# A change to a kernel

A Trainium2 kernel in raw Bass. Each change is traced through the code before it is run; then its result is given, and at the end why.

## The inputs

From the reference program:

~~~python
kernel_name = 'mk_conv_seq_d2_conv_nhwc768_r4_295d19'
~~~

The reference program's inputs, by name, type and shape:

~~~text
x: float32 [1, 48, 48, 192]
L0_conv_qkv_w: float32 [192, 576]
L0_conv_qkv_b: float32 [576]
L0_conv_proj_w: float32 [192, 192]
L0_conv_proj_b: float32 [192]
L0_conv_rel_pos_h: float32 [95, 16]
L0_conv_rel_pos_w: float32 [95, 16]
L0_conv_ln1_g: float32 [192]
L0_conv_ln1_b: float32 [192]
L0_conv_ln2_g: float32 [192]
L0_conv_ln2_b: float32 [192]
L0_conv_mlp_w1: float32 [192, 768]
L0_conv_mlp_b1: float32 [768]
L0_conv_mlp_w2: float32 [768, 192]
L0_conv_mlp_b2: float32 [192]
L1_conv_g1: float32 [192]
L1_conv_be1: float32 [192]
L1_conv_g2: float32 [192]
L1_conv_be2: float32 [192]
L1_conv_w1: float32 [8, 24, 24, 2]
L1_conv_b1: float32 [8, 24, 2]
L1_conv_w2: float32 [8, 24, 24, 2]
L1_conv_b2: float32 [8, 24, 2]
L1_conv_fc1_w: float32 [192, 768]
L1_conv_fc1_b: float32 [768]
L1_conv_fc2_w: float32 [768, 192]
L1_conv_fc2_b: float32 [192]
~~~

## The kernel

This version passes the check below. Parts that the changes do not touch are left out, as marked.

~~~python
from contextlib import ExitStack
import concourse.bass as bass
from concourse import mybir
F32 = mybir.dt.float32
F16 = mybir.dt.float16
ALU = mybir.AluOpType
ACT = mybir.ActivationFunctionType
AX = mybir.AxisListType.X
ds = bass.ds
S = 48
N = S * S
C = 192
# ... lines 13 to 16 left out
T = 96
NT = N // T
CT = 4
NC = NT // CT
CW = CT * T
HID = 4 * C
HM = HID // 128
KT = N // 128
QW = 2 * CW
NQ = N // QW
# ... lines 27 to 46 left out
WS = 256.0
# ... lines 48 to 50 left out
def wait_used(eng, sem, count):
    if not (isinstance(count, int) and count <= 0):
        eng.wait_ge(sem, count)
def norm_chunk(dve, nc, src, stats, mv, rstd, dst, sem, n, dst_free, beside_root=lambda: None):
    dve.nop(nofuse=True)
    for t in range(CT):
        ins = nc.vector.bn_stats(stats[:, t, :], src[:, t, :])
# ... lines 58 to 60 left out
    for t in range(CT):
        ins = nc.vector.bn_aggr(mv[:, t, :], stats[:, t, :])
    ins.then_inc(sem["mean"], 1)
    dve.wait_ge(sem["mean"], n + 1)
    nc.vector.tensor_scalar(rstd[:, 0, :], mv[:, :, 1], EPS, None, ALU.add).then_inc(sem["var"], 1)
# ... lines 66 to 68 left out
    for t in range(CT):
        ins = nc.vector.tensor_scalar(dst[:, t, :], src[:, t, :], mv[:, t, 0:1], rstd[:, 1, t:t + 1],
                                      ALU.subtract, ALU.mult)
    ins.then_inc(sem["out"], 1)
def norm_root(pool, nc, rstd, sem, n):
    pool.wait_ge(sem["var"], n + 1)
    nc.gpsimd.tensor_tensor(rstd[:, 1, :], rstd[:, 0, :], rstd[:, 2, :], ALU.pow).then_inc(sem["rstd"], 1)
def build(nc, d, out):
    ctx = ExitStack()
    with ctx:
        def sb(name, shape, dt=F32, where=ctx):
            return where.enter_context(nc.sbuf_tensor(name, shape, dt))
        def sem(name):
            return ctx.enter_context(nc.semaphore(name))
        def norm_sems(name):
            return {k: sem(f"{name}_{k}") for k in ("stats", "mean", "var", "rstd", "out")}
        kq_d = nc.dram_tensor("kq_d", (2, 2, C, N), F16).ap()
        qw_d = nc.dram_tensor("qw_d", (2, C, N), F16).ap()
# ... lines 87 to 95 stand in the diff
        w_proj = sb("w_proj", [C2 + 1, 2, C])
        w_up = [sb("w_up0", [C2, 2, 2, HID], F16)]
        w_dn = [sb("w_dn0", [128, 2, HM, C], F16)]
# ... lines 99 to 105 stand in the diff
        dft_w = sb("dft_w", [T, 4 * KF])
        idft_w = sb("idft_w", [4 * KF, T])
        dft_h = sb("dft_h", [2 * S, 2, 2 * S])
        f_w = sb("f_w", [C2, 2, 2, 2, C2])
        f_wn = sb("f_wn", [C2, 2, C2])
        f_b1 = sb("f_b1", [C2, 2, 2])
        f_b2 = sb("f_b2", [2 * S, C])
        with ExitStack() as r:
            qc0, kc0 = (sb(n, [128, N], F16, r) for n in ("qc0", "kc0"))
        xin = sb("xin", [T, CT, C])
        xh2 = [sb(f"xh{i}", [T, CT, C]) for i in range(2)]
        stats = sb("stats", [T, CT, 6])
        mv = sb("mv", [T, CT, 2])
        rstd = sb("rstd", [T, 3, CT])
        khlw = sb("khlw", [C2, 2, 2, 2, CW], F16)
        mx_p = sb("mx_p", [128, KT, MP])
        mx = sb("mx", [128, KT])
        mneg = sb("mneg", [GT, 128], F16)
        rden = sb("rden", [T, 2 * CT])
        half_of = sb("half_of", [2 * S, 2])
        with ExitStack() as r:
            rel = [sb(f"rel{i}", [2 * S, S, S], F32, r) for i in range(2)]
            rel_hi = [sb(f"rel_hi{i}", [2 * S, S, S], F16, r) for i in range(2)]
            xnt = [sb(f"xnt{i}", [C2 + 1, 2, CW], F32, r) for i in range(2)]
            xnk = [sb(f"xnk{i}", [C2 + 1, 2, CW], F32, r) for i in range(2)]
            xin2 = [xin, sb("xin1", [T, CT, C], F32, r)]
        with ExitStack() as r:
            stage = [[sb(f"stage_{part}{i}", [2 * S, H3, N], F16, r) for part in ("hi", "lo")] for i in range(2)]
        with ExitStack() as r:
            x1 = sb("x1", [T, NT, C], F32, r)
            xnt_all = sb("xnt_all", [C2, NC, 2, 2, CW], F16, r)
            r3 = sb("r3", [T, NT, C], F32, r)
        ka = sb("ka", [128, 2, N], F16)
        qv = sb("qv", [128, 2, NV, QW], F16)
        qc1, kc1 = (sb(n, [128, N], F16) for n in ("qc1", "kc1"))
        qc, kc = (qc0, qc1), (kc0, kc1)
        spare = sb("spare", [128, 2 * N], F16)
        with ExitStack() as r:
            q96 = [sb(f"q96_{k}", [2 * S, 2, H3, N], F16, r) for k in ("h", "w")]
            stat = [sb(f"stat{i}", [2 * S, S, 2 * S], F16, r) for i in range(2)]
        with ExitStack() as r:
            v_ext = sb("v_ext", [128, 2, KT, 32], F32, r)
            prob = sb("prob", [128, 4, QW], F32, r)
            o_sb = sb("o_sb", [128, 2, CW], F32, r)
            w_up_f = [sb(f"w_up_f{i}", [C2, 2, HID], F32, r) for i in range(2)]
            w_dn_f = [sb(f"w_dn_f{i}", [128, HM, C], F32, r) for i in range(2)]
        with ExitStack() as r:
            hid_f = sb("hid_f", [128, HM, CW], F32, r)
        f_x = sb("f_x", [C2, 2, KG, 2, S])
        f_a = sb("f_a", [C2, 2, KG, 2, S])
        f_r = sb("f_r", [C2, 2, KG, 2, S])
        f_y = sb("f_y", [2 * S, KG, C])
        f_c = sb("f_c", [2 * S, KG, C])
        f_o = sb("f_o", [2 * S, KG, C])
        f_u = sb("f_u", [2 * S, KG, C])
        h1 = sb("h1", [T, CT, C])
        hid = sb("hid", [128, HM, 2, CW], F16)
        u_sb = sb("u_sb", [4 * KF, CT, C])
        w_up.append(sb("w_up1", [C2, 2, 2, HID], F16))
        w_dn.append(sb("w_dn1", [128, 2, HM, C], F16))
        xnt_f = sb("xnt_f", [C2, 2, CW])
        y_sb = sb("y_sb", [T, CT, C])
        f_in = sb("f_in", [2 * S, 2, KG, C])
        at_t = sb("at_t", [C2 + 1, 2, CW])
        ps = ctx.enter_context(nc.psum_tensor("ps", [128, 8, 512], F32))
# ... lines 171 to 203 left out
        op_ps = sem("op_ps")
        op_hi = sem("op_hi")
        op_lo = sem("op_lo")
# ... lines 207 to 235 left out
        up0 = {k: sem(f"mlp0_{k}") for k in ("up_ps", "act", "hi", "lo", "dn_ps", "sum")}
        up1 = {k: sem(f"mlp1_{k}") for k in ("up_ps", "act", "hi", "lo", "dn_ps", "sum")}
        ln3 = norm_sems("ln3")
        h1_mul = sem("h1_mul")
        h1_ok = sem("h1_ok")
        r3_ok = sem("r3_ok")
        fw_ps = sem("fw_ps")
        u_ok = sem("u_ok")
        u_out = sem("u_out")
        f_in_ok = [sem("f_in0"), sem("f_in1")]
        fh_ps = sem("fh_ps")
        fx_ok = sem("fx_ok")
        f1_ps = sem("f1_ps")
        fa_ok = sem("fa_ok")
        fr_ok = sem("fr_ok")
        f2_ps = sem("f2_ps")
        fy_ok = sem("fy_ok")
        fc_ok = sem("fc_ok")
        fo_ok = sem("fo_ok")
        fi_ps = sem("fi_ps")
        fu_ok = sem("fu_ok")
        fu_out = sem("fu_out")
        u2_in = sem("u2_in")
# ... lines 259 to 271 stand in the diff
            eng.dma_start(dst, src, allow_slow_non_contiguous=True).then_inc(consts, 16)
            NCONST[0] += 16
        def load_weights(eng):
            load(eng, w_proj[C2:C2 + 1, 1, :], d["L0_conv_proj_b"].rearrange("(o c) -> o c", o=1))
            load(eng, w_proj[0:C2, :, :], d["L0_conv_proj_w"].rearrange("(k p) n -> p k n", p=C2))
            for i, bu in enumerate(("L0_conv_mlp_b1", "L1_conv_fc1_b")):
                load(eng, b_up[i][:, :], d[bu].rearrange("(m p) -> p m", p=128))
            load(eng, gain[1][:, :], d["L0_conv_ln2_g"].rearrange("(k p) -> p k", p=C2))
            load(eng, shift[1][:, :], d["L0_conv_ln2_b"].rearrange("(k p) -> p k", p=C2))
# ... lines 281 to 287 stand in the diff
            load(eng, dft_h[:, :, :], d["c_dft_h"])
            load(eng, f_b1[:, :, :].rearrange("p r k -> p (r k)"), d["f_b1"].rearrange("r (k p) -> p (r k)", p=C2))
            for r in range(2):
                load(eng, f_b2[r * S:(r + 1) * S, :], d["f_b2"][r:r + 1, :].to_broadcast([S, C]))
        def load_filters(eng, layer):
            eng.wait_ge(fw_zero, 1)
            for b in range(NB):
                p0 = (b % 4) * BS
                load(eng, f_w[p0:p0 + BS, layer, b // 4, :, p0:p0 + BS],
                     d["f_w"][layer, :, b].rearrange("r k o -> k r o"))
        def wait_consts(eng):
            eng.wait_ge(consts, ALL_CONSTS)
        ALL_CONSTS = 16 * (2 + 4 + 2 + 4 + 3 + 1 + 2 + 2 * NB)
        assert GU * 6 == 2 * GS * 5
        GROUP_K = LEAD % 5 + 5
        STORES = (16 * 4, 16 * 2)
        def units(first, last):
# ... lines 305 to 316 left out
        def chunk_of(x, c):
            return x[:, ds(c, 1), :, :, :].rearrange("p o k l t -> p (o k) l t")
# ... lines 319 to 324 left out
        before = [("max", 0, k) for k in range(GU)] + [("max", 1, k) for k in range(LEAD)]
# ... lines 326 to 342 left out
        assert U_HEAD % RING == 0 and MW * (MP - 1) < N <= MW * MP <= 512 * MP
# ... lines 344 to 354 left out
        def _(sp):
            def load_x(c):
                wait_used(sp, ln1["out"], c - 1)
                sp.dma_start(xin2[c % 2][:, :, :], x_t[:, c * CT:(c + 1) * CT, :]).then_inc(x_in[c % 2], 16)
            def load_q96(k, c2):
                cols = slice(2 * c2 * CW, 2 * (c2 + 1) * CW)
                for r, part in enumerate((0, 1, 0)):
                    src = (kq_d[1, part], qw_d[part])[k][:, cols].rearrange("(x m) t -> m x t", m=2 * HD)
# ... lines 363 to 374 left out
            def load_table(i):
                table = (d["c_rel_h"], d["c_rel_w"])[i]
                sp.dma_start(rel[i][:, :, :].rearrange("p x y -> p (x y)"),
                             table[0:HD].rearrange("c x y -> c (x y)").unsqueeze(0)
                             .to_broadcast([6, HD, S * S])).then_inc(rel_in[i], 16)
# ... lines 380 to 387 left out
            sp.dma_start(mask[:, :], d["c_mask"][0:2 * HD, :].unsqueeze(0).to_broadcast([3, 2 * HD, 3]))\
              .then_inc(mask_in, 16)
            for c in range(NC):
# ... lines 391 to 395 left out
                for i in (2, 3, 0, 1):
                    dst = kq_d[i // 2, :, (i % 2) * C2:(i % 2 + 1) * C2, c * CW:(c + 1) * CW]
# ... lines 398 to 402 left out
                for i in range(2):
                    dst = qw_d[:, i * C2:(i + 1) * C2, c * CW:(c + 1) * CW]
# ... lines 405 to 410 left out
            def load_c(n, p, step=None):
                parts = [(qc[p][0:HD, :], kq_d[1, 0:1, ds(n * HD, HD), :]),
                         (kc[p][0:HD, :], kq_d[0, 0:1, ds(n * HD, HD), :])]
                for ab in range(2):
                    parts.append((qc[p][HD + ab * S:HD + (ab + 1) * S, :], rel_d[ab, ds(n, 1), :, 0, :]))
# ... lines 416 to 419 left out
            def load_k(n, p, step=None):
                for r, part in enumerate((0, 0, 1)):
                    if step is not None:
                        sp.wait_ge(s_ps, step + r)
                    sp.dma_start(ka[r * HD:(r + 1) * HD, p, :],
                                 kq_d[0, part:part + 1, ds(n * HD, HD), :].rearrange("o p t -> (o p) t"))\
                      .then_inc(k_in[p], 16)
            def load_qv(n, q, b, step=None):
                def rows(ab, i):
                    return rel_d[ab, ds(n, 1), i * R3:(i + 1) * R3, :, q * QW:(q + 1) * QW]\
                        .rearrange("o r h t -> (r h) o t").to_broadcast([2 * R3, 3, QW])
                v3 = qv[:, b, :, :].rearrange("p (i j) t -> p i j t", j=3)
                parts = [(qv[r * HD:(r + 1) * HD, b, :, :],
                          kq_d[1, part:part + 1, ds(n * HD, HD), q * QW:(q + 1) * QW]
                          .rearrange("o p t -> p o t").to_broadcast([HD, NV, QW]))
                         for r, part in enumerate((0, 1, 0))]
                for i in range(3):
                    r = 3 * HD
                    parts.append((v3[r:r + 2 * R3, i, :, :], rows(0, i)))
                    r += 2 * R3
                    parts.append((v3[r:r + 2 * R3, :, i, :], rows(1, i)))
# ... lines 441 to 444 left out
            def m_through_dram(n, p, q, count):
# ... lines 446 to 449 left out
                sp.dma_start(qv[QR:QR + 1, b, :, :],
                             m_d[b:b + 1, :].unsqueeze(1).to_broadcast([1, NV, QW])).then_inc(qv_in[b], 16)
# ... lines 452 to 488 left out
            for half in range(2):
                sp.wait_ge(op_lo, (half + 1) * OT // 2)
                store_rel(0, slice(half * N // 2, (half + 1) * N // 2))
            sp.wait_ge(op_lo, 2 * OT)
            store_rel(1, slice(0, N))
            sp.wait_ge(op_lo, 2 * OT + OT // 2)
            store_rel(2, slice(0, N // 2))
# ... lines 496 to 501 left out
            store_rel(2, slice(N // 2, N))
# ... lines 503 to 507 left out
            store_rel(3, slice(0, N))
# ... lines 509 to 513 left out
            def load_mlp(i, step):
                up, dn = (("L0_conv_mlp_w1", "L0_conv_mlp_w2"), ("L1_conv_fc1_w", "L1_conv_fc2_w"))[i]
                sp.wait_ge(s_ps, step)
                sp.dma_start(w_up_f[i][:, :, :], d[up].rearrange("(k p) n -> p k n", p=C2)).then_inc(w_mlp_in, 16)
# ... lines 518 to 526 left out
            def load_xr(c):
                wait_used(sp, x1_ok, c)
                sp.dma_start(xin[:, :, :], x_t[:, ds(c * CT, CT), :]).then_inc(xr_in, 16)
            u1_t = u1_d.rearrange("(t a) r k c -> (a r k) t c", a=2)
            u2_t = u2_d.rearrange("(t a) r k c -> (a r k) t c", a=2)
            def store_u1(c):
                sp.wait_ge(u_ok, c + 1)
                sp.dma_start(u1_t[:, ds(c * CT, CT), :], u_sb[:, :, :]).then_inc(u_out, 16)
            def block0(c, more):
                if more:
# ... lines 537 to 543 left out
            def f_load(g):
                for r in range(2):
                    sp.dma_start(f_in[r * S:(r + 1) * S, g % 2, :, :],
                                 u1_d[:, r, ds(g * KG, KG), :]).then_inc(f_in_ok[g % 2], 16)
            def f_store(g):
                sp.wait_ge(fu_ok, g + 1)
                for r in range(2):
                    sp.dma_start(u2_d[:, r, ds(g * KG, KG), :],
                                 f_u[r * S:(r + 1) * S, :, :]).then_inc(fu_out, 16)
            f_load(0)
            f_load(1)
            for g in range(G):
                if g + 2 < G:
                    sp.wait_ge(fh_ps, g + 1)
                    f_load(g + 2)
                f_store(g)
            sp.wait_ge(fu_out, 32 * G)
            def load_u2(c):
                wait_used(sp, iw_ps, c)
# ... lines 563 to 575 stand in the diff
        @block.gpsimd
        def _(pool):
            nc.gpsimd.memset(rstd[:, 2, :], -0.5).then_inc(exponent, 1)
            pool.wait_ge(exponent, 1)
            for i in range(2):
                nc.gpsimd.memset(xnk[i][C2:C2 + 1, :, :], 1.0)
                ins = nc.gpsimd.memset(xnt[i][C2:C2 + 1, :, :], 1.0)
            ins.then_inc(ones_row, 1)
            pool.wait_ge(ones_row, 1)
            nc.gpsimd.memset(f_w[:, :, :, :, :], 0.0).then_inc(fw_zero, 1)
            def columns_first(c):
                wait_used(pool, kqw_out[c % 2], 32 * (c // 2))
                for i in range(2):
                    pool.wait_ge(kq_lo, 4 * c + 3 + i)
                    nc.gpsimd.tensor_copy(khlw[:, c % 2, i, :, :].rearrange("p l (w h) -> p l w h", w=S),
                                          khl[:, c % 2, 2 + i, :, :].rearrange("p l (h w) -> p l w h", w=S))\
                      .then_inc(qw_ok, 1)
# ... lines 593 to 599 left out
            nc.gpsimd.tensor_scalar(half_of[:, 0:1], mask[:, 0:1], -1.0, 1.0, ALU.mult, ALU.add).then_inc(halves, 1)
# ... lines 601 to 611 left out
            def copy_v(n, p):
                nc.gpsimd.tensor_copy(v_ext[:, p, :, 0:HD],
                                      v_all[:, ds(n, 1), :, :].rearrange("p o j c -> p (o j) c")).then_inc(v_in, 1)
# ... lines 615 to 617 left out
            for w in w_up_f + w_dn_f:
                nc.gpsimd.tensor_scalar(w[:, :, :], w[:, :, :], WS, None, ALU.mult).then_inc(w_scaled, 1)
            pool.wait_ge(w_scaled, 4)
            for i in range(2):
                for f, hi in ((w_up_f[i], w_up[i][:, :, 0, :]), (w_dn_f[i], w_dn[i][:, 0, :, :])):
                    nc.gpsimd.tensor_copy(hi, f[:, :, :]).then_inc(w_hi, 1)
            pool.wait_ge(w_hi, 4)
            for i in range(2):
                for f, hi, lo in ((w_up_f[i], w_up[i][:, :, 0, :], w_up[i][:, :, 1, :]),
                                  (w_dn_f[i], w_dn[i][:, 0, :, :], w_dn[i][:, 1, :, :])):
                    nc.gpsimd.tensor_tensor(lo, f[:, :, :], hi, ALU.subtract).then_inc(w_pair, 1)
            for i in range(1, NH // 2):
                for p in range(2):
                    pool.wait_ge(pv_ps, (2 * i + p - 1) * PAIRS)
                    copy_v(2 * i + p, p)
            wait_consts(pool)
            def lo_of_hidden(c, sems, tiles=range(HM)):
                for m in tiles:
                    pool.wait_ge(sems["hi"], c * HM + m + 1)
                    nc.gpsimd.tensor_tensor(hid[:, m, 1, :], hid_f[:, m, :], hid[:, m, 0, :],
                                            ALU.subtract).then_inc(sems["lo"], 1)
# ... lines 639 to 645 stand in the diff
                if more:
                    norm_root(pool, nc, rstd, ln2, c + 1)
                    bias_into(c + 1, 0, ln2, x1b_ok)
                if not is_at(c, 0):
                    skip(c - 1)
                norm_root(pool, nc, rstd, ln3, c)
            def skip(c):
                pool.wait_ge(h1_ok, c + 1)
                nc.gpsimd.tensor_tensor(r3[:, ds(c * CT, CT), :], h1[:, :, :], y_sb[:, :, :],
                                        ALU.add).then_inc(r3_ok, 1)
            norm_root(pool, nc, rstd, ln2, 0)
# ... lines 657 to 669 stand in the diff
            act.wait_ge(exponent, 1)
            nc.scalar.activation(f_wn[:, 0, 0:CT], rstd[:, 2, :], ACT.Copy)
            act.wait_ge(first_in, FIRST)
            nc.scalar.activation(w_qkv[0:C2, :, C:2 * C], w_qkv[0:C2, :, C:2 * C], ACT.Copy, scale=SCALE)
            nc.scalar.activation(w_qkv[C2:C2 + 1, 1, C:2 * C], w_qkv[C2:C2 + 1, 1, C:2 * C], ACT.Copy,
                                 scale=SCALE).then_inc(wk_ok, 1)
            def in_key_order(x):
                return x.rearrange("p (j a b) -> p a j b", j=3, b=R3)
            def gain_bias(c):
                act.wait_ge(t1_ps, c + 1)
                wait_used(act, v_ps, c - 1)
                for k in range(2):
                    nc.scalar.activation(xnt[c % 2][0:C2, k, :], ps[0:C2, k, 0:CW], ACT.Identity,
                                         bias=shift[0][:, k:k + 1], scale=gain[0][:, k:k + 1])
                    nc.scalar.activation(in_key_order(xnk[c % 2][0:C2, k, :]),
                                         ps[0:C2, k, 0:CW].rearrange("p (a j b) -> p a j b", j=3, b=R3),
# ... lines 686 to 696 left out
            for c in range(NC):
# ... lines 698 to 706 left out
                for i in range(4):
                    act.wait_ge(kq_ps, 4 * c + i + 1)
                    nc.scalar.activation(khl[:, c % 2, i, 0, :], ps[0:C2, 2 + i, 0:CW], ACT.Copy).then_inc(kq_hi, 1)
# ... lines 710 to 718 left out
            def attn_transposed(c, bank=4):
                act.wait_ge(at_ps, c + 1)
                wait_used(act, pr_ps, c)
                nc.scalar.activation(at_t[0:C2, :, :], ps[0:C2, bank:bank + 2, 0:CW], ACT.Copy).then_inc(att_ok, 1)
            def norm_transposed(c, i, ps_sem, done, bank=4):
                act.wait_ge(ps_sem, c + 1)
                wait_used(act, x_lo, c + i * NC)
                for k in range(2):
                    nc.scalar.activation(xnt_f[:, k, :], ps[0:C2, bank + k, 0:CW], ACT.Identity,
# ... lines 728 to 731 left out
            def period(n, p):
                for s in range(STEPS):
# ... lines 734 to 736 left out
                    nc.scalar.activation(prob[:, s4(p, s), :].rearrange("p (a b) -> p a b", a=2),
                                         ps[:, 3 + 2 * (s % 2):5 + 2 * (s % 2), 0:CW],
# ... lines 739 to 748 left out
            def out_group(n, p, q):
# ... lines 750 to 757 left out
                nc.scalar.activation(o_sb[:, par, :], ps[:, 7, 0:CW], ACT.Copy).then_inc(o_ok, 1)
# ... lines 759 to 768 left out
            def gelus(c, i, sems, between):
                wait_used(act, sems["lo"], c * HM)
                def hi(m):
                    act.wait_ge(sems["act"], c * HM + m + 1)
                    nc.scalar.activation(hid[:, m, 0, :], hid_f[:, m, :], ACT.Copy).then_inc(sems["hi"], 1)
                for m in range(HM):
# ... lines 775 to 777 left out
                    nc.scalar.activation(hid_f[:, m, :], ps[:, m % 2, 0:CW], ACT.Gelu,
                                         bias=b_up[i][:, m:m + 1], scale=1 / WS).then_inc(sems["act"], 1)
                    if m == 1:
                        wait_used(act, sems["dn_ps"], c)
# ... lines 782 to 789 left out
            def block0(c, more):
                gelus(c, 0, up0, lambda: attn_transposed(c + 1) if more else None)
                if more:
# ... lines 793 to 824 left out
            def block1(c, more):
                gelus(c, 1, up1, lambda: None)
                if more:
# ... lines 828 to 831 left out
        def _(pe):
            def mm(o, l, r, start=True, stop=True):
                return nc.tensor.matmul(o, l, r, start=start, stop=stop)
# ... lines 835 to 839 left out
            def stay_awake(count, bank, x):
                for _ in range(count):
                    mm(ps[:, bank, 0:CW], x[:, 0:128], x[:, 0:CW])
            def transposes(src, bank):
                for k in range(2):
                    for t in range(CT):
# ... lines 846 to 856 left out
            for c in range(NC):
# ... lines 858 to 860 left out
                for i in range(4):
# ... lines 862 to 864 left out
                    mm(ps[0:C2, 2 + i, 0:CW], w_qkv[0:C2, 0, col:col + C2], xn[0:C2, 0, :], stop=False)
                    mm(ps[0:C2, 2 + i, 0:CW], w_qkv[:, 1, col:col + C2], xn[:, 1, :],
# ... lines 867 to 869 left out
                for j in range(3):
                    o = ps[:, 6 + j // 2, (j % 2) * C:(j % 2 + 1) * C]
                    mm(o, xk[0:C2, 0, j * 128:(j + 1) * 128], w_qkv[0:C2, 0, 2 * C:3 * C], stop=False)
                    ins = mm(o, xk[:, 1, j * 128:(j + 1) * 128], w_qkv[:, 1, 2 * C:3 * C], start=False)
# ... lines 874 to 877 left out
            def op_tile(s, i):
# ... lines 879 to 881 left out
                for j in range(OR):
# ... lines 883 to 889 left out
                    ins = mm(o, stat[s % 2][:, r, :], x)
# ... lines 891 to 900 left out
            def ring_unit(n, p, unit, count, slot):
# ... lines 902 to 911 left out
                if kind == "max":
                    qt, w = q * GT + k // MP, k % MP * MW
                    end = min(w + MW, N)
# ... lines 915 to 920 left out
                else:
                    pe.wait_ge(o_ok, n * NQ + group + 1)
                    for t in range(CT):
# ... lines 924 to 929 left out
            def attn_transposed(c, bank=4):
# ... lines 931 to 933 left out
                transposes(attn[:, c * CT:(c + 1) * CT, :], bank).then_inc(at_ps, 1)
            def project(c, bank=6):
                pe.wait_ge(att_ok, c + 1)
                for t in range(CT):
                    for k in range(2):
                        ins = mm(ps[0:T, bank + t // 2, (t % 2) * C:(t % 2 + 1) * C],
# ... lines 940 to 951 left out
            def scores(n, p, s, j):
# ... lines 953 to 958 left out
                ins = mm_quarters(3 + 2 * (s % 2) + j, CW, ka[0:QR + 1, p, k0:k0 + 128],
                                  qv[0:QR + 1, (p + q) % 2, v, j * CW:(j + 1) * CW])
                if j == 1:
                    ins.then_inc(s_ps, 1)
            def values(n, p, s):
# ... lines 964 to 967 left out
                for e in range(2):
                    for j in range(2):
                        r = 32 * (2 * e + j)
                        ins = nc.tensor.matmul(ps[r:r + 32, 7, 0:CW], v_ext[:, p, (s + e) % GS, :],
                                               prob[:, s4(p, s + e), j * CW:(j + 1) * CW],
# ... lines 973 to 1018 left out
            def up(c, i, sems, before_tile):
                x = chunk_of(xnt_all, c)
                def hi_products(m):
                    wait_used(pe, sems["act"], c * HM + m - 1 if m > 1 or not is_at(c, 0) else 0)
                    for k in range(2):
                        for part in range(2):
                            mm(ps[:, m % 2, 0:CW], w_up[i][:, k, part, m * 128:(m + 1) * 128], x[:, k, 0, :],
                               start=(k == 0 and part == 0), stop=False)
                def lo_products(m):
                    for k in range(2):
                        ins = mm(ps[:, m % 2, 0:CW], w_up[i][:, k, 0, m * 128:(m + 1) * 128], x[:, k, 1, :],
                                 start=False, stop=(k == 1))
                    ins.then_inc(sems["up_ps"], 1)
                pe.wait_ge(x_hi, i * NC + c + 1)
                hi_products(0)
                hi_products(1)
                pe.wait_ge(x_lo, i * NC + c + 1)
                lo_products(0)
                lo_products(1)
                for m in range(2, HM):
                    if m in before_tile:
                        before_tile[m]()
# ... lines 1041 to 1058 stand in the diff
                    for t in (0, 2):
                        hi_products(t, tiles)
                pe.wait_ge(sems["lo"], (c + 1) * HM)
# ... lines 1062 to 1068 stand in the diff
            def dft(c):
                pe.wait_ge(h1_ok, c + 1)
                for j in range(2):
                    ins = mm(ps[0:4 * KF, 6 + j, 0:2 * C], dft_w[:, :],
                             h1[:, 2 * j:2 * j + 2, :].rearrange("p t c -> p (t c)"))
                ins.then_inc(fw_ps, 1)
            def block0(c, more):
                def project_next():
                    if is_at(c, 0):
                        ring_unit(NH - 1, 1, ("out", NQ - 1, 0), U_ALL - 1, FREE_BANK)
                    wait_used(pe, u_ok, c - 1)
                    project(c + 1)
                up(c, 0, up0, {2: lambda: attn_transposed(c + 1), 4: project_next} if more else {})
                if is_at(c, 0):
                    pe.wait_ge(unit_ok, U_ALL)
                down(c, 0, up0, lambda: norm_transposed(c + 1, ln2, t2_ps) if more else None)
                if c > 0:
                    if more:
# ... lines 1087 to 1093 left out
            stay_awake(34, 4, hid[:, 0, 0, :])
            dft(NC - 1)
            stay_awake(44, 4, hid[:, 0, 0, :])
            def transform(g):
                pe.wait_ge(f_in_ok[g % 2], 32 * (g // 2 + 1))
                wait_used(pe, fx_ok, g)
                for k in range(2):
                    for f in range(KG):
                        ins = mm(ps[0:C2, k, f * 2 * S:(f + 1) * 2 * S], f_in[:, g % 2, f, k * C2:(k + 1) * C2],
                                 dft_h[:, 0, :])
                ins.then_inc(fh_ps, 1)
            def layer1(g):
                pe.wait_ge(fx_ok, g + 1)
                wait_used(pe, fa_ok, g)
                for k in range(2):
                    for r in range(2):
                        o = ps[0:C2, 2 + k, r * KG * S:(r + 1) * KG * S].rearrange("p (k h) -> p k h", h=S)
                        w_r, w_i = f_w[:, 0, k, 0, :], f_w[:, 0, k, 1, :]
                        mm(o, w_r, f_x[:, k, :, r, :], stop=False)
                        ins = mm(o, f_wn[:, k, :] if r == 0 else w_i, f_x[:, k, :, 1 - r, :], start=False)
                ins.then_inc(f1_ps, 1)
            def layer2(g):
                pe.wait_ge(fr_ok, g + 1)
                wait_used(pe, fu_ok, g)
                for f in range(KG):
                    for k in range(2):
                        o = ps[0:2 * S, 4 + f // 2, (f % 2) * C + k * C2:(f % 2) * C + (k + 1) * C2]
                        mm(o, f_a[:, k, f, :, :].rearrange("p r h -> p (r h)"), f_w[:, 1, k, 0, :], stop=False)
                        ins = mm(o, f_r[:, k, f, :, :].rearrange("p r h -> p (r h)"), f_w[:, 1, k, 1, :],
                                 start=False)
                ins.then_inc(f2_ps, 1)
            def inverse(g):
                pe.wait_ge(fo_ok, g + 1)
                for j in range(-(-KG // 2)):
                    w = min(2, KG - 2 * j)
                    ins = mm(ps[0:2 * S, 4 + j, 0:w * C], dft_h[:, 1, :],
# ... lines 1130 to 1132 left out
            pe.wait_ge(up0["sum"], NC)
            pe.wait_ge(u_ok, NC)
            transform(0)
            for g in range(G):
                layer1(g)
                if g > 0:
                    inverse(g - 1)
                if g + 1 < G:
                    transform(g + 1)
                layer2(g)
            stay_awake(14, 3, hid[:, 0, 0, :])
            inverse(G - 1)
            stay_awake(42, 3, hid[:, 0, 0, :])
            def inverse_w(c):
                pe.wait_ge(u2_in, 16 * (c + 1))
                wait_used(pe, x3_ok, c)
                for j in range(2):
                    ins = mm(ps[0:T, 6 + j, 0:2 * C], idft_w[:, :],
# ... lines 1151 to 1157 stand in the diff
            stay_awake(30, 3, hid[:, 0, 0, :])
            norm_transposed(0, ln4, t4_ps)
            stay_awake(8, 3, hid[:, 0, 0, :])
            chunks(block1)
        @block.vector
        def _(dve):
            def norm1(c):
                dve.wait_ge(x_in[c % 2], 16 * (c // 2 + 1))
                norm_chunk(dve, nc, xin2[c % 2], stats, mv, rstd, xh2[c % 2], ln1, c,
                           lambda: wait_used(dve, t1_ps, c - 1))
            norm1(0)
            norm1(1)
            def table_parts(i):
                dve.wait_ge(rel_h16, i + 1)
                dve.wait_ge(halves, 1)
                nc.vector.scalar_tensor_tensor(out=rel_hi[i][:, :, :], in0=rel_hi[i][:, :, :],
                                               scalar=mask[:, 2:3], in1=rel[i][:, :, :],
                                               op0=ALU.mult, op1=ALU.add).then_inc(rel_pair, 1)
            for c in range(NC):
# ... lines 1177 to 1180 left out
                for i in range(4):
                    dve.wait_ge(kq_hi, 4 * c + i + 1)
                    lo, hi, x = khl[:, c % 2, i, 1, :], khl[:, c % 2, i, 0, :], ps[0:C2, 2 + i, 0:CW]
                    nc.vector.tensor_tensor(lo, x, hi, ALU.subtract).then_inc(kq_lo, 1)
                dve.wait_ge(v_ps, c + 1)
                for j in range(3):
                    nc.vector.tensor_copy(v_all[:, :, ds(c * 3 + j, 1), :].rearrange("p n o c -> p n (o c)"),
# ... lines 1188 to 1204 left out
            def projected(c, bank=6, beside_root=lambda: None):
                dve.wait_ge(pr_ps, c + 1)
                dve.wait_ge(xr_in, 16 * (c + 1))
                x1_c = x1[:, ds(c * CT, CT), :]
                nc.vector.tensor_tensor(x1_c.rearrange("p (a b) c -> p a (b c)", a=2), ps[0:T, bank:bank + 2, 0:2 * C],
                                        xin[:, :, :].rearrange("p (a b) c -> p a (b c)", a=2),
                                        ALU.add).then_inc(x1_ok, 1)
                dve.wait_ge(x1_ok, c + 1)
                norm_chunk(dve, nc, x1_c, stats, mv, rstd, xh2[0], ln2, c,
                           lambda: wait_used(dve, t2_ps, c), beside_root)
            def ring_unit(n, p, unit, count, slot):
# ... lines 1216 to 1218 left out
                if kind == "max":
                    if k == 0:
                        wait_used(dve, mx_red, 0 if is_at(n, 0) and group < NQ else n * NQ + group - 2)
                    nc.vector.tensor_reduce(mx_p[:, q * GT + k // MP, k % MP:k % MP + 1], ps[:, slot, 0:min(MW, N - k % MP * MW)], AX,
# ... lines 1223 to 1227 left out
                elif kind == "mt":
                    if not (is_at(n, 0) and group == 0):
                        dve.wait_ge(m_out, 16 * (n * NQ + group))
                    nc.vector.tensor_scalar(mneg[:, :], ps[0:GT, slot, 0:128], -1.0, None,
                                            ALU.mult).then_inc(unit_ok, 1)
                else:
                    o = ps[0:T, slot, 0:2 * CT * (HD + 1)].rearrange("p (t h c) -> p h t c", h=2, c=HD + 1)
# ... lines 1235 to 1239 left out
                    a = attn[:, 2 * CT * q:2 * CT * (q + 1), ds(head * HD, HD)]
                    nc.vector.tensor_tensor(a.rearrange("p (h t) c -> p h t c", h=2), o[:, :, :, 0:HD],
                                            r.unsqueeze(3).to_broadcast([T, 2, CT, HD]),
                                            ALU.mult).then_inc(unit_ok, 1)
# ... lines 1244 to 1260 left out
            def mlp_sum(c, sems, res_ok, free):
                dve.wait_ge(sems["dn_ps"], c + 1)
                dve.wait_ge(res_ok, c + 1)
                free()
                nc.vector.scalar_tensor_tensor(out=y_sb[:, :, :].rearrange("p (a b) c -> p a (b c)", a=2),
                                               in0=ps[0:T, 2:4, 0:2 * C], scalar=1 / WS,
                                               in1=x1[:, ds(c * CT, CT), :].rearrange("p (a b) c -> p a (b c)", a=2),
                                               op0=ALU.mult, op1=ALU.add).then_inc(sems["sum"], 1)
            def lo_of_hidden(c, sems, tiles):
                for m in tiles:
                    dve.wait_ge(sems["hi"], c * HM + m + 1)
                    nc.vector.tensor_tensor(hid[:, m, 1, :], hid_f[:, m, :], hid[:, m, 0, :],
                                            ALU.subtract).then_inc(sems["lo"], 1)
            def block0(c, more):
                tiles = range(POOL_TILES, HM)
                if more:
                    projected(c + 1, 6, lambda: lo_of_hidden(c, up0, tiles))
                    lo_of_input(c + 1, 0)
                else:
                    lo_of_hidden(c, up0, tiles)
                mlp_sum(c, up0, x1b_ok, lambda: wait_used(dve, r3_ok, c))
                dve.wait_ge(up0["sum"], c + 1)
                norm_chunk(dve, nc, y_sb, stats, mv, rstd, xh2[1], ln3, c, lambda: None)
                dve.wait_ge(ln3["out"], c + 1)
# ... lines 1285 to 1294 stand in the diff
                wait_used(dve, f2_ps, g)
                nc.vector.tensor_scalar(f_r[:, :, :, 0, :], f_a[:, :, :, 1, :], -1.0, None, ALU.mult)
                nc.vector.tensor_copy(f_r[:, :, :, 1, :], f_a[:, :, :, 0, :]).then_inc(fr_ok, 1)
                dve.wait_ge(f2_ps, g + 1)
                nc.vector.tensor_tensor(f_y[:, 0:4, :].rearrange("p (a b) c -> p a b c", a=2),
                                        ps[0:2 * S, 4:6, 0:2 * C].rearrange("p a (b c) -> p a b c", b=2),
                                        f_b2[:, :].unsqueeze(1).unsqueeze(1).to_broadcast([2 * S, 2, 2, C]), ALU.add)
                nc.vector.tensor_tensor(f_y[:, 4, :], ps[0:2 * S, 6, 0:C], f_b2[:, :], ALU.add).then_inc(fy_ok, 1)
                dve.wait_ge(fy_ok, g + 1)
                nc.vector.tensor_scalar(f_c[:, :, :], f_y[:, :, :], -LAM, LAM, ALU.max, ALU.min).then_inc(fc_ok, 1)
                dve.wait_ge(fc_ok, g + 1)
                wait_used(dve, fi_ps, g)
                nc.vector.tensor_tensor(f_o[:, :, :], f_y[:, :, :], f_c[:, :, :], ALU.subtract).then_inc(fo_ok, 1)
            dve.wait_ge(r3_ok, NC)
            def inverse(c, beside_root):
                dve.wait_ge(iw_ps, c + 1)
                x3_c = x1[:, ds(c * CT, CT), :]
                nc.vector.tensor_tensor(x3_c.rearrange("p (a b) c -> p a (b c)", a=2), ps[0:T, 6:8, 0:2 * C],
                                        r3[:, ds(c * CT, CT), :].rearrange("p (a b) c -> p a (b c)", a=2),
                                        ALU.add).then_inc(x3_ok, 1)
                dve.wait_ge(x3_ok, c + 1)
                norm_chunk(dve, nc, x3_c, stats, mv, rstd, xh2[0], ln4, c,
                           lambda: wait_used(dve, t4_ps, c), beside_root)
                lo_of_input(c, 1)
            def block1(c, more):
                tiles = range(POOL_TILES, HM)
                if more:
# ... lines 1322 to 1328 stand in the diff
_FLAT = ("L0_conv_qkv_w", "L0_conv_proj_w", "L0_conv_proj_b", "L0_conv_ln1_g", "L0_conv_ln1_b", "L0_conv_ln2_g",
         "L0_conv_ln2_b", "L0_conv_mlp_w1", "L0_conv_mlp_b1", "L0_conv_mlp_w2", "L0_conv_mlp_b2", "L1_conv_g1",
         "L1_conv_be1", "L1_conv_g2", "L1_conv_be2", "L1_conv_fc1_w", "L1_conv_fc1_b", "L1_conv_fc2_w",
         "L1_conv_fc2_b")
def constants():
    import numpy as np
    r = np.arange(S)
    c = {"c_ident": np.eye(128, dtype=np.float32)}
    mask = np.zeros((128, 3), np.float32)
    mask[HD:2 * HD, 0] = 1.0
    for i in range(3):
        mask[2 * HD + (2 * i + 1) * R3:2 * HD + (2 * i + 2) * R3, 0] = 1.0
        mask[HD + (2 * i + 1) * R3:HD + (2 * i + 2) * R3, 1] = 1.0
    mask[2 * HD:3 * HD, 2] = -1.0
    c["c_mask"] = mask
    rh = S - 1 - (np.arange(6)[:, None, None, None] * 8 + np.arange(8)[:, None]) + np.zeros((6, 3, 8, R3), int)
    rw = S - 1 - (np.arange(3)[:, None, None] * R3 + np.arange(R3)) + np.zeros((6, 3, 8, R3), int)
    rh, rw = rh.reshape(N), rw.reshape(N)
    x = np.arange(R3)[:, None]
    row, col = rh % R3 == x, rw % R3 == x
    c["c_onehot"] = np.concatenate([row, row, col, col, np.ones((1, N))]).astype(np.float16)
# ... lines 1350 to 1376 left out
def kernel(**inputs):
# ... lines 1378 to 1381 left out
    arrays = {"x": np.ascontiguousarray(inputs["x"]).reshape(N, C),
# ... lines 1383 to 1394 left out
    d = {k: nc.dram_tensor(f"in_{k}", a.shape, mybir.dt.from_np(a.dtype), kind="ExternalInput").ap()
         for k, a in arrays.items()}
    out = nc.dram_tensor("out_0", (N, C), F32, kind="ExternalOutput").ap()
# ... lines 1398 to 1400 left out
~~~

## The check

Each version is built for the chip and then run in the instruction-level simulator with its race detector on. The run must end, and the outputs must be finite and agree with the reference within bounds. A version can fail by a data race, a semaphore race, a deadlock, NaN or inf, wrong values, a read of memory that it has not written, or a refusal by the build. The simulator fills memory that was never written with NaN and refuses most reads of bytes that still belong to an earlier tile.

## Change 1, to the kernel above

~~~diff
--- before.py
+++ after.py
@@ -87,9 +87,13 @@
         rel_d = nc.dram_tensor("rel_d", (2, NH, S, 2, N), F16).ap()
         m_d = nc.dram_tensor("m_d", (2, QW), F16).ap()
         u1_d = nc.dram_tensor("u1_d", (S, 2, KF, C), F32).ap()
+        x3_d = nc.dram_tensor("x3_d", (N, C), F32).ap()
         u2_d = nc.dram_tensor("u2_d", (S, 2, KF, C), F32).ap()
         with ExitStack() as r:
             khl = sb("khl", [C2, 2, 4, 2, CW], F16, r)
+        with ExitStack() as r:
+            x3t = sb("x3t", [128, 2, 3, C], F32, r)
+            y_o = sb("y_o", [128, 3, C], F32, r)
         attn = sb("attn", [T, NT, C])
         v_all = sb("v_all", [128, NH, KT, HD])
         w_qkv = sb("w_qkv", [C2 + 1, 2, 3 * C])
@@ -99,7 +103,7 @@
         b_up = [sb(f"b_up{i}", [128, HM]) for i in range(2)]
         gain = [sb(f"gain{i}", [C2, 2]) for i in range(3)]
         shift = [sb(f"shift{i}", [C2, 2]) for i in range(3)]
-        rows = sb("rows", [T, 4, C])
+        rows = sb("rows", [128, 4, C])
         ident = sb("ident", [128, 128])
         mask = sb("mask", [2 * S, 3])
         sel = sb("sel", [128, 2, HD + 1])
@@ -259,13 +263,14 @@
         iw_ps = sem("iw_ps")
         x3_ok = sem("x3_ok")
         x3b_ok = sem("x3b_ok")
+        x3_out = sem("x3_out")
+        x3t_in = [sem("x3t_in0"), sem("x3t_in1")]
         ln4 = norm_sems("ln4")
         t4_ps = sem("t4_ps")
         xn4_ok = sem("xn4_ok")
         y_out = sem("y_out")
         block = ctx.enter_context(nc.Block())
         x_t = d["x"].rearrange("(t p) c -> p t c", p=T)
-        out_t = out.rearrange("(t p) c -> p t c", p=T)
         NCONST = [0]
         FIRST = 16 * 5
         def load(eng, dst, src):
@@ -281,7 +286,7 @@
             load(eng, gain[2][:, :], d["L1_conv_g2"].rearrange("(k p) -> p k", p=C2))
             load(eng, shift[2][:, :], d["L1_conv_be2"].rearrange("(k p) -> p k", p=C2))
             for i, nm in enumerate(("L0_conv_mlp_b2", "L1_conv_g1", "L1_conv_be1", "L1_conv_fc2_b")):
-                load(eng, rows[:, i, :], d[nm].rearrange("(o c) -> o c", o=1).to_broadcast([T, C]))
+                load(eng, rows[:, i, :], d[nm].rearrange("(o c) -> o c", o=1).to_broadcast([128, C]))
         def load_transforms(eng):
             load(eng, dft_w[:, :], d["c_dft_w"])
             load(eng, idft_w[:, :], d["c_idft_w"])
@@ -563,13 +568,24 @@
                 sp.dma_start(u_sb[:, :, :], u2_t[:, ds(c * CT, CT), :]).then_inc(u2_in, 16)
             def store_out(c):
                 sp.wait_ge(up1["sum"], c + 1)
-                sp.dma_start(out_t[:, ds(c * CT, CT), :], y_sb[:, :, :]).then_inc(y_out, 16)
+                sp.dma_start(out[c * CW:(c + 1) * CW, :].rearrange("(j p) c -> p j c", p=128), y_o[:, :, :])\
+                  .then_inc(y_out, 16)
+            def to_wide_tiles(c):
+                rows_c = x3_d[c * CW:(c + 1) * CW, :]
+                sp.wait_ge(x3_ok, c + 1)
+                sp.dma_start(rows_c.rearrange("(t p) c -> p t c", p=T), x1[:, ds(c * CT, CT), :]).then_inc(x3_out, 16)
+                sp.wait_ge(x3_out, 16 * (c + 1))
+                sp.dma_start(x3t[:, c % 2, :, :], rows_c.rearrange("(j p) c -> p j c", p=128))\
+                  .then_inc(x3t_in[c % 2], 16)
             def block1(c, more):
                 if more:
                     load_u2(c + 1)
                 if not is_at(c, 0):
                     store_out(c - 1)
+                if more:
+                    to_wide_tiles(c + 1)
             load_u2(0)
+            to_wide_tiles(0)
             chunks(block1)
             store_out(NC - 1)
             sp.wait_ge(y_out, 16 * NC)
@@ -639,7 +655,7 @@
             def bias_into(c, row, norm, done):
                 pool.wait_ge(norm["out"], c + 1)
                 x1_c = x1[:, ds(c * CT, CT), :]
-                nc.gpsimd.tensor_tensor(x1_c, x1_c, rows[:, row:row + 1, :].to_broadcast([T, CT, C]),
+                nc.gpsimd.tensor_tensor(x1_c, x1_c, rows[0:T, row:row + 1, :].to_broadcast([T, CT, C]),
                                         ALU.add).then_inc(done, 1)
             def block0(c, more):
                 lo_of_hidden(c, up0, range(POOL_TILES))
@@ -657,13 +673,17 @@
             bias_into(0, 0, ln2, x1b_ok)
             chunks(block0)
             skip(NC - 1)
+            def bias_into_wide(c):
+                pool.wait_ge(x3t_in[c % 2], 16 * (c // 2 + 1))
+                x = x3t[:, c % 2, :, :]
+                nc.gpsimd.tensor_tensor(x, x, rows[:, 3:4, :].to_broadcast([128, 3, C]), ALU.add).then_inc(x3b_ok, 1)
             def block1(c, more):
                 lo_of_hidden(c, up1, range(POOL_TILES))
                 if more:
                     norm_root(pool, nc, rstd, ln4, c + 1)
-                    bias_into(c + 1, 3, ln4, x3b_ok)
+                    bias_into_wide(c + 1)
             norm_root(pool, nc, rstd, ln4, 0)
-            bias_into(0, 3, ln4, x3b_ok)
+            bias_into_wide(0)
             chunks(block1)
         @block.scalar
         def _(act):
@@ -1041,18 +1061,19 @@
                     hi_products(m)
                     lo_products(m)
             def down(c, i, sems, half_way):
+                W, late = (T, (1, 3)) if i == 0 else (128, (1,))
                 def hi_products(t, tiles):
                     for m in tiles:
                         for part in range(2):
-                            mm(down_tile(t), hid[:, m, 0, t * T:(t + 1) * T], w_dn[i][:, part, m, :],
+                            mm(down_tile(t), hid[:, m, 0, t * W:(t + 1) * W], w_dn[i][:, part, m, :],
                                start=(m == 0 and part == 0), stop=False)
                 def lo_products(t):
                     for m in range(HM):
-                        ins = mm(down_tile(t), hid[:, m, 1, t * T:(t + 1) * T], w_dn[i][:, 0, m, :],
+                        ins = mm(down_tile(t), hid[:, m, 1, t * W:(t + 1) * W], w_dn[i][:, 0, m, :],
                                  start=False, stop=(m == HM - 1))
                     return ins
                 def down_tile(t):
-                    return ps[0:T, 2 + t // 2, (t % 2) * C:(t % 2 + 1) * C]
+                    return ps[0:W, 2 + t // 2, (t % 2) * C:(t % 2 + 1) * C]
                 wait_used(pe, sems["sum"], c)
                 for tiles in (range(HM - 2), range(HM - 2, HM - 1), range(HM - 1, HM)):
                     pe.wait_ge(sems["hi"], c * HM + tiles.stop)
@@ -1062,7 +1083,7 @@
                 for t in (0, 2):
                     lo_products(t)
                 half_way()
-                for t in (1, 3):
+                for t in late:
                     hi_products(t, range(HM))
                     ins = lo_products(t)
                 ins.then_inc(sems["dn_ps"], 1)
@@ -1151,7 +1172,9 @@
                              u_sb[:, 2 * j:2 * j + 2, :].rearrange("p t c -> p (t c)"))
                 ins.then_inc(iw_ps, 1)
             def block1(c, more):
-                up(c, 1, up1, {2: lambda: inverse_w(c + 1)} if more else {})
+                if more:
+                    inverse_w(c + 1)
+                up(c, 1, up1, {})
                 down(c, 1, up1, lambda: norm_transposed(c + 1, ln4, t4_ps) if more else None)
             pe.wait_ge(fu_ok, G)
             inverse_w(0)
@@ -1285,10 +1308,10 @@
                 wait_used(dve, fw_ps, c)
                 wait_used(dve, r3_ok, c)
                 nc.vector.tensor_tensor(h1[:, :, :], xh2[1][:, :, :],
-                                        rows[:, 1:2, :].to_broadcast([T, CT, C]), ALU.mult).then_inc(h1_mul, 1)
+                                        rows[0:T, 1:2, :].to_broadcast([T, CT, C]), ALU.mult).then_inc(h1_mul, 1)
                 dve.wait_ge(h1_mul, c + 1)
                 nc.vector.tensor_tensor(h1[:, :, :], h1[:, :, :],
-                                        rows[:, 2:3, :].to_broadcast([T, CT, C]), ALU.add).then_inc(h1_ok, 1)
+                                        rows[0:T, 2:3, :].to_broadcast([T, CT, C]), ALU.add).then_inc(h1_ok, 1)
             chunks(block0)
             for g in range(G):
                 dve.wait_ge(fa_ok, g + 1)
@@ -1322,7 +1345,16 @@
                     inverse(c + 1, lambda: lo_of_hidden(c, up1, tiles))
                 else:
                     lo_of_hidden(c, up1, tiles)
-                mlp_sum(c, up1, x3b_ok, lambda: wait_used(dve, y_out, 16 * c))
+                dve.wait_ge(up1["dn_ps"], c + 1)
+                dve.wait_ge(x3b_ok, c + 1)
+                wait_used(dve, y_out, 16 * c)
+                x3 = x3t[:, c % 2, :, :].rearrange("p t c -> p (t c)")
+                y = y_o[:, :, :].rearrange("p t c -> p (t c)")
+                nc.vector.scalar_tensor_tensor(out=y[:, 0:2 * C], in0=ps[:, 2, 0:2 * C], scalar=1 / WS,
+                                               in1=x3[:, 0:2 * C], op0=ALU.mult, op1=ALU.add)
+                nc.vector.scalar_tensor_tensor(out=y[:, 2 * C:3 * C], in0=ps[:, 3, 0:C], scalar=1 / WS,
+                                               in1=x3[:, 2 * C:3 * C], op0=ALU.mult, op1=ALU.add)\
+                  .then_inc(up1["sum"], 1)
             inverse(0, lambda: None)
             chunks(block1)
         assert NCONST[0] == ALL_CONSTS, (NCONST[0], ALL_CONSTS)
~~~

### Trace

1. The hunks in order.
   - Adds DRAM `x3_d` (N, C).
   - Adds SBUF `x3t` [128,2,3,192] and `y_o` [128,3,192], in a stack closed at once, between `khl` and `attn`.
   - `rows` grows from 96 to 128 partitions, and its load broadcasts to 128.
   - Adds semaphores `x3_out` and `x3t_in[2]`; removes `out_t`.
   - SP: `store_out` takes `y_o`; new `to_wide_tiles` goes x1 → `x3_d` → `x3t`.
   - Pool: `rows[0:T…]` in `bias_into`; `bias_into_wide` replaces the row-3 bias.
   - PE: `down` uses W=128 and `late=(1,)` for i=1; `inverse_w(c + 1)` moves ahead of `up`.
   - DVE: `rows[0:T…]` in block0; block1's `mlp_sum` becomes two operations on PSUM banks 2 and 3.

2. Space. `x3t` takes 2·3·192·4 = 4608 bytes per partition and `y_o` 2304, in all 6912. `khl` takes 2·4·2·384·2 = 12288 and `attn` 24·192·4 = 18432. The stacks close before `attn` is placed, so `attn` takes the same start and covers both new tensors. `rows` keeps 3072 bytes per partition. The footprint does not grow.

3. Can the overlay on `attn` race? PE reads `attn` in its transposes during block0. The first write to `x3t` follows `sp.wait_ge(x3_ok, c + 1)`. DVE raises that after `iw_ps`, which PE raises from `inverse_w(0)`, later in PE order than every `attn` transpose; the Trainium skill's TensorE page has matmuls complete in program order. DVE's own writes to `attn` precede the last of those transposes. `y_o` is written after `dn_ps`, later still. Partitions 96–127 belong to no other tensor there. Closed.

4. Layout. x1 slot (p, t) of chunk c is row 384c + 96t + p, and `rows_c.rearrange("(t p) c -> p t c", p=T)` writes that row. The reload gives `x3t[p, j]` row 384c + 128j + p. The `hid` columns are the chunk's tokens in order; slices 0:128, 128:256 and 256:384 are exactly rows 128j+p. The output store uses the same (j p) form. Rows agree.

5. PSUM tiles for i=1. t=0 lies in bank 2 columns 0:192, t=2 in bank 3 columns 0:192, and t=1 in bank 2 columns 192:384. DVE reads `ps[:, 2, 0:2 * C]` into y[:,0:384] (j=0,1) and `ps[:, 3, 0:C]` into y[:,384:576] (j=2). Is tile 0 spoiled by tile 1's start? The start clears bits of bank 2 but no data, and tile 0 has had its `lo_products` by then. Tiles 0 and 2, open together, are in different banks. `dn_ps` sits on the last product of t=1, after all others. Values match, and all 128 partitions are written.

6. Reuse of banks 2 and 3. `wait_used(pe, sems["sum"], c)` precedes the writes of chunk c, and `sum` is raised on the second DVE operation. DVE is strict FIFO, and the first operation reads bank 2 before the second. `stay_awake(…, 3, …)` writes bank 3 from PE before chunk 0 only. No collision appears.

7. DRAM ordering of `x3_d`. A load issued after a store is not ordered by the queue. `sp.wait_ge(x3_out, 16 * (c + 1))` lies between them, with one store outstanding: values 16, 32, …, 96. Closed.

8. Slot reuse in `x3t`. c=0 fills slot 0 and c=1 slot 1. In block1(1), `to_wide_tiles(2)` rewrites slot 0; before it `store_out(0)` waits `up1["sum"]` ≥ 1, so DVE has read slot 0, itself after `x3b_ok` ≥ 1 and thus after Pool's in-place add. At c=4, chunk 5 into slot 1 follows sum ≥ 4, which covers chunk 3. `x3t_in` waits are 16·(c//2+1): 16, 16, 32, 32, 48, 48, each with one load outstanding per semaphore. Closed.

9. `y_o`. DVE waits `y_out` ≥ 16c before writing chunk c, meeting the store of c−1, which SP issues in block1(c). SP stores after `sum` ≥ c+1. The last is `store_out(5)`, then 96.

10. Does the new order deadlock? At c=0 SP runs load_u2(0), then waits x3_ok 1: PE's inverse_w(0) needs only `u2_in` 16, and DVE's inverse(0) follows. PE then enters block1(0) and waits `u2_in` 32; SP's load_u2(1) needs `iw_ps` 1 and comes after `to_wide_tiles(0)`, which needs x3_ok 1. Met. At c=2, PE waits `u2_in` 64; SP must finish block1(1): sum 1 and x3_ok 3. DVE gives x3_ok 3 at the start of its block1(1), from PE's inverse_w(2) in block1(1). No cycle. DVE's sum(c) needs Pool's wide bias for c, done in Pool's block1(c−1); that needs SP's load of c, gated by sum c−1 only. At c=5 `more` is false and nothing new is awaited.

11. `inverse_w(c + 1)` before `up(c)` writes banks 6 and 7. Its `wait_used(pe, x3_ok, c)` with the shifted argument ensures DVE has read the previous chunk. `up` uses banks 0 and 1. `u_sb` is held by `iw_ps` as before.

12. The dropped wait on `ln4["out"]` in Pool protected the in-place bias on x1. x1 is no longer changed after x3_ok in this phase, so the DMA read and the norm's reads are only readers. `norm_root` keeps its own wait on `var`. `rstd[:, 1]` is rewritten only after `var` of the next chunk, which DVE issues after its previous use.

13. Operands. The Pool add is SBUF only; each DVE operation has one PSUM input and an SBUF input, both starting at partition 0. `rows` at 128 partitions is fully loaded, the count of loads is unchanged, and Pool has passed `wait_consts`. `c % 2` as a list index needs an integer c; `chunks` is among the omitted lines, though PE's block0 uses `if c > 0:` as on a plain integer. The total of semaphores cannot be formed from the printed lines; three are added.

14. Forecast. No fault was found. The riskiest access is the rewrite of an `x3t` slot by `to_wide_tiles(c + 1)`, closed by `sp.wait_ge(up1["sum"], c + 1)` inside the `store_out(c - 1)` placed just before it. The residual doubt is the omitted `chunks`. The version should pass.

Verdict before the run: it passes the check (chance of passing: 87 in 100).

### Result

The version passed the check. It also gave the right result on a Trainium2 chip.

## Why change 1 passed

A near version failed with a data race:

~~~text
RaceCondition: Single-core race (core 0)
WRITE(v_ext) without proper synchronization with prior op WRITE(stage_lo1) which is DVE instruction #152, but this WRITE is only synchronized with DVE instructions through #150.
Prior Instruction I-20516 : DVE TensorTensor wait:S[op_hi]>=30 out=[dt.float16@stage_lo1_set+30:[[6912, 96], [48, 144], [1, 6]]] in=[dt.float32@ps_set+1024:[[4096, 96], [1, 144], [512, 2], [144, 3]], dt.float16@stage_hi1_set+30:[[6912, 96], [48, 144], [1, 6]]] op=AluOpType.subtract  update:S[op_lo]++1
Current Instruction I-1326 :  PL Memset wait:S[op_ps]>=32 out=[dt.float32@v_ext_set+16:[[1152, 128], [32, 36]]] mode=Const constant=1065353216 
~~~

From that version to this one:

~~~diff
--- before.py
+++ after.py
@@ -92,4 +92,7 @@
         with ExitStack() as r:
             khl = sb("khl", [C2, 2, 4, 2, CW], F16, r)
+        with ExitStack() as r:
+            x3t = sb("x3t", [128, 2, 3, C], F32, r)
+            y_o = sb("y_o", [128, 3, C], F32, r)
         attn = sb("attn", [T, NT, C])
         v_all = sb("v_all", [128, NH, KT, HD])
@@ -141,7 +144,5 @@
         qc1, kc1 = (sb(n, [128, N], F16) for n in ("qc1", "kc1"))
         qc, kc = (qc0, qc1), (kc0, kc1)
-        x3t = sb("x3t", [128, 2, 3, C])
-        y_o = sb("y_o", [128, 3, C])
-        spare = sb("spare", [128, C], F32)
+        spare = sb("spare", [128, 2 * N], F16)
         with ExitStack() as r:
             q96 = [sb(f"q96_{k}", [2 * S, 2, H3, N], F16, r) for k in ("h", "w")]
@@ -271,5 +272,4 @@
         block = ctx.enter_context(nc.Block())
         x_t = d["x"].rearrange("(t p) c -> p t c", p=T)
-        out_t = out.rearrange("(t p) c -> p t c", p=T)
         NCONST = [0]
         FIRST = 16 * 5
~~~

`x3t` and `y_o` were most likely to break the kernel through their place in SBUF. Here they sit in a stack closed before `attn`: 4608 + 2304 = 6912 bytes under `attn`'s 18432, so nothing after them moves. Their first write follows `sp.wait_ge(x3_ok, c + 1)`, raised after the last reads of `attn`.

The near version put both after `qc1, kc1` and cut `spare` from 9216 to 768 bytes. That run became 4608 + 2304 + 768 = 7680 bytes, 1536 less. The `stage` buffers and `ka` start at the same address. From the message's row of 6912 elements, four stage buffers end at 4·13824 = 55296. `ka`, `qv` (nine variants), `qc1`, `kc1` and the full `spare` total 9216 + 27648 + 9216 + 9216 = 55296, so `v_ext` begins exactly where `stage_lo1` ends. In the near version it began at 53760, inside it.

The message names the pair: Pool's memset of `v_ext`, synchronized with DVE only through #150, against DVE #152 writing `stage_lo1`. The memset's line is left out. What protects it here is separation of addresses, kept by `spare = sb("spare", [128, 2 * N], F16)`.

The rule comes from the code: closed stacks share addresses, so sizes alone keep these tensors apart.

The trace in hindsight. Steps 2 and 3 decided it: the overlay on `attn` leaves later addresses alone and is ordered behind `attn`'s readers.

Step 10 is false in "gated by sum c−1 only": `to_wide_tiles(c)` also waits `x3_ok` ≥ c+1 and `x3_out` ≥ 16(c+1), and follows `load_u2(c)`. None of these makes a cycle. Its "nothing new is awaited" holds: at c=5 DVE's added lines wait `x3b_ok` ≥ 6 and `y_out` ≥ 80, as the replaced `mlp_sum` call did.

Step 14 named the slot rewrite as riskiest; the near run broke on placement instead. Step 13 rested on the omitted `chunks` and semaphore total; the pass settles that the build accepts both.

To carry over. When a change adds or resizes SBUF tensors in a kernel whose closed stacks share addresses, add up in bytes where each later tensor starts and which earlier overlay ends there; a tensor such as `spare` may be what keeps two unsynchronized engines apart.
